# A change to a kernel

A Trainium2 kernel in raw Bass. Each change is traced through the code before it is run; then its result is given, and at the end why.

## The inputs

From the reference program:

~~~python
kernel_name = 'mk_adaln_attn_ffn_d2_seqx_r8_88fc5b'
~~~

The reference program's inputs, by name, type and shape:

~~~text
x: float32 [32, 32, 128]
itok_B_0_8: int32 [32]
itok_B_2_61: int32 [32]
itok_B_0_2: int32 [32]
L0_cond_W1: float32 [10, 128, 32]
L0_cond_b1: float32 [10, 32]
L0_cond_W2: float32 [10, 32, 128]
L0_cond_b2: float32 [10, 128]
L0_cond_gamma: float32 [10, 128]
L0_cond_beta: float32 [10, 128]
L0_attn_Wq: float32 [128, 128]
L0_attn_bq: float32 [128]
L0_attn_Wk: float32 [128, 128]
L0_attn_bk: float32 [128]
L0_attn_Wv: float32 [128, 128]
L0_attn_bv: float32 [128]
L0_attn_Wo: float32 [128, 128]
L0_attn_bo: float32 [128]
L0_cond2_weight: float32 [64, 128, 128]
L0_cond2_bias: float32 [64, 128]
L0_ffn_W1: float32 [128, 512]
L0_ffn_b1: float32 [512]
L0_ffn_A1: float32 [3, 128, 8]
L0_ffn_B1: float32 [3, 8, 512]
L0_ffn_R1: float32 [128, 3]
L0_ffn_W2: float32 [512, 128]
L0_ffn_b2: float32 [128]
L0_ffn_A2: float32 [3, 512, 8]
L0_ffn_B2: float32 [3, 8, 128]
L0_ffn_R2: float32 [512, 3]
L1_cond_expert_wi: float32 [4, 128, 512]
L1_cond_expert_wo: float32 [4, 512, 128]
L1_cond_share_wi: float32 [3, 128, 512]
L1_cond_share_wo: float32 [3, 512, 128]
L1_cond_gate_vecs: float32 [3, 4]
L1_cond_gate_w1: float32 [512, 128]
L1_cond_gate_w2: float32 [128, 4]
L1_attn_Wq: float32 [8, 128, 128]
L1_attn_bq: float32 [8, 128]
L1_attn_Wk: float32 [8, 128, 128]
L1_attn_bk: float32 [8, 128]
L1_attn_Wv: float32 [8, 128, 128]
L1_attn_bv: float32 [8, 128]
L1_attn_Wo: float32 [8, 128, 128]
L1_attn_bo: float32 [8, 128]
L1_attn_ln1_s: float32 [8, 128]
L1_attn_ln1_b: float32 [8, 128]
L1_attn_W1: float32 [8, 128, 512]
L1_attn_b1: float32 [8, 512]
L1_attn_W2: float32 [8, 512, 128]
L1_attn_b2: float32 [8, 128]
L1_attn_ln2_s: float32 [8, 128]
L1_attn_ln2_b: float32 [8, 128]
L1_cond2_wi: float32 [5, 128, 512]
L1_cond2_wo: float32 [5, 512, 128]
L1_cond2_swi: float32 [2, 128, 512]
L1_cond2_swo: float32 [2, 512, 128]
L1_cond2_g1: float32 [384, 128]
L1_cond2_g2: float32 [128, 3]
L1_ffn_q_node_w: float32 [15, 128]
L1_ffn_q_node_b: float32 [15]
L1_ffn_q_w1: float32 [16, 128, 64]
L1_ffn_q_b1: float32 [16, 64]
L1_ffn_q_w2: float32 [16, 64, 128]
L1_ffn_q_b2: float32 [16, 128]
L1_ffn_k_node_w: float32 [15, 128]
L1_ffn_k_node_b: float32 [15]
L1_ffn_k_w1: float32 [16, 128, 64]
L1_ffn_k_b1: float32 [16, 64]
L1_ffn_k_w2: float32 [16, 64, 128]
L1_ffn_k_b2: float32 [16, 128]
L1_ffn_v_node_w: float32 [15, 128]
L1_ffn_v_node_b: float32 [15]
L1_ffn_v_w1: float32 [16, 128, 64]
L1_ffn_v_b1: float32 [16, 64]
L1_ffn_v_w2: float32 [16, 64, 128]
L1_ffn_v_b2: float32 [16, 128]
~~~

## The kernel

This version passes the check below. Parts that the changes do not touch are left out, as marked.

~~~python
from contextlib import ExitStack
import numpy as np
import concourse.bass as bass
from concourse import mybir
F32 = mybir.dt.float32
BF16 = mybir.dt.bfloat16
F32R = mybir.dt.float32r
I32 = mybir.dt.int32
ALU = mybir.AluOpType
ACT = mybir.ActivationFunctionType
AX_X = mybir.AxisListType.X
P = 128
B, S, D = 32, 32, 128
HALVES = (0, 1)
HB = B // 2
HT = HB * S
TILES = HT // P
# ... lines 18 to 20 left out
HEADS, HD = 16, 8
QUAD = 32
HPQ = QUAD // HD
HG = HEADS // HPQ
GB = 4
NG = HB // GB
CATS = 64
FF = 512
FC = FF // P
ME, MR = 3, 8
MER = ME * MR
L1E, L1S = 4, 3
TYPES = 3
L2S = 2
LAYERS = 8
TREES, LEAVES, LEAFW = 3, 16, 64
NODES = LEAVES - 1
# ... lines 38 to 41 left out
LV = 7 + FC
V_BQ, V_BK, V_BV, V_S1, V_B1, V_S2, V_B2, V_FF = range(8)
R_LEAF = LV * LAYERS
# ... lines 45 to 57 stand in the diff
    k[:, K_IOTA] = p
    for c in range(LCH):
# ... lines 60 to 70 left out
    for h in range(HEADS):
        ang = np.concatenate([h * inv, h * inv])
        for d in range(HD):
            row = h * HD + d
            rot[row, row] = np.cos(ang[d])
            rot[row, row + 1 if d % 2 == 0 else row - 1] = -np.sin(ang[d]) if d % 2 == 0 else np.sin(ang[d])
    k[:, K_ROPEQ:K_ROPEQ + P] = rot.T / np.sqrt(HD)
# ... lines 78 to 93 stand in the diff
        self.eng, self.sem, self.n, self.base = eng, sem, 0, None
    def step(self, ins):
        ins.then_inc(self.sem, 1)
        self.n += 1
    def sync(self):
        self.eng.wait_ge(self.sem, self.n if self.base is None else self.base + self.n)
    def link(self, ins):
        self.step(ins)
        self.sync()
# ... lines 103 to 109 left out
def network(nc, I, konst, out):
    ctx = ExitStack()
    with ctx:
        def sb(name, shape, dt=F32):
            return ctx.enter_context(nc.sbuf_tensor(name, shape, dt))
        kc = sb("kc", [P, K_END])
        ident, rope_q, rope_k = (kc[:, k:k + P] for k in (K_IDENT, K_ROPEQ, K_ROPEK))
        vmask = kc[:, K_VMASK:K_VMASK + P]
        rows0 = sb("rows0", [R_END0, P])
        cols0 = sb("cols0", [P, R_END0])
        rows = sb("rows", [P, P])
        cols = sb("cols", [P, P])
        ids = sb("ids", [P, 3, B], I32)
        idf = sb("idf", [P, 3, B])
        ones = sb("ones", [1, P])
# ... lines 125 to 130 left out
        type_mask = sb("type_mask", [P, TYPES, B])
# ... lines 132 to 147 left out
        NE1 = L1S + L1E
        gate1 = sb("gate1", [P, L1S + 1, D])
        gate2 = sb("gate2", [P, L1S + 1])
        gate1b = sb("gate1b", [P, L2S + 1, D])
        gate2b = sb("gate2b", [P, L2S + 1])
        gvec = sb("gvec", [TYPES, 3, L1E])
        gred = sb("gred", [TYPES, 4])
        type_coef = sb("type_coef", [P, L1E, B])
        wl = [sb(f"wl{s}", [P, 4 * D + 2 * FF]) for s in range(2)]
        vl = [sb(f"vl{s}", [P, LV]) for s in range(2)]
        bias3 = sb("bias3", [3, 2 * LAYERS, D], BF16)
# ... lines 159 to 166 stand in the diff
        xt = [sb(f"xt{n}", [P, 2, TILES, D]) for n in range(2)]
        cf = sb("cf", [P, 2, HT])
# ... lines 169 to 174 left out
        small = sb("small", [P, 2, 64])
        small2 = sb("small2", [P, 2, 64])
# ... lines 177 to 187 stand in the diff
            def sb_once(name, shape):
                return once.enter_context(nc.sbuf_tensor(name, shape, F32))
            big = sb_once("big", [P, B * D])
# ... lines 191 to 193 left out
            arena = sb_once("arena", [P, NE1, 2, FF])
# ... lines 195 to 210 left out
        ps = [ctx.enter_context(nc.psum_tensor(f"ps{h}", [P, BANKS, HT], F32)) for h in HALVES]
# ... lines 212 to 215 left out
        S_ = Sems()
        names = """ld_rb p_rb p_own ld_const ld_ids ld_x ld_rows0 ld_rows ld_a1 ld_a ld_b ld_cat ld_c ld_d ld_gv ld_e ld_f0 ld_f1 ld_g ld_h st_out
            dve k_mem p_mm p_mmc p_keyb p_hot
            p_gw
# ... lines 220 to 230 stand in the diff
        def w_tree(t):
            w = tree_v[:, :] if t == 2 else big[:, t * 2 * LFC * P:(t + 1) * 2 * LFC * P]
            return w.rearrange("p (a c n) -> p a c n", a=2, c=LFC)
        def tok(h, i):
            return slice(i * P, (i + 1) * P)
        def z(h, n, k=1):
            return Z[h][:, n, :] if k == 1 else Z[h][:, n:n + k, :]
        def by_batch(ap):
            return ap.rearrange("p (b s) -> p b s", s=S)
        def row_part(n):
            return row_parts[:, n * 2 * LAYERS * D:(n + 1) * 2 * LAYERS * D]
        def spread(ap, n):
            return ap.unsqueeze(len(ap.shape)).to_broadcast([*ap.shape, n])
# ... lines 244 to 247 left out
        def norm_count(l, h, n):
            first = isinstance(l, int) and l == 0
            last = isinstance(l, int) and l == LAYERS - 1
# ... lines 251 to 271 left out
        def _(sp):
            def load(dst, src, sem):
# ... lines 274 to 280 stand in the diff
                load(ids[:, n, :], row(name).to_broadcast([P, B]), "ld_ids")
            sp.wait_ge(S_["k_mem"], 3)
# ... lines 283 to 330 left out
            load(w2f[:, :, :], I["L0_ffn_W2"].rearrange("(c p) n -> p c n", p=P), "ld_d")
            def load_ffns(wi, wo, n, at, sem):
                load(arena[:, at:at + n, 0, :], I[wi][0:n].rearrange("e d f -> d e f"), sem)
# ... lines 334 to 341 stand in the diff
                one = bass.ds(l, 1)
                for n, q in enumerate("qkvo"):
# ... lines 344 to 354 left out
            sp.wait_ge(S_["p_mmc"], PREP["cols"])
            for s in range(2):
                load_layer(s, s)
# ... lines 358 to 377 stand in the diff
                    load_layer(it * 2 + (2 + s), s)
            for h in HALVES:
                sp.wait_ge(S_["h_fin"], h + 1)
# ... lines 381 to 384 left out
        def _(pool):
# ... lines 386 to 388 left out
            nc.gpsimd.memset(ones[:, :], 1.0).then_inc(S_["k_mem"], 1)
# ... lines 390 to 400 left out
            for n in range(2 * NG):
# ... lines 402 to 406 left out
                src = cf[:, h][:, g * GB * S:(g + 1) * GB * S].rearrange("p (b s) -> p b s", s=S)
# ... lines 408 to 413 left out
            def split_weights(k, ffns):
                for f in ffns:
                    if f >= 2:
                        pool.wait_ge(S_[k + "_acc"], 2 * (f - 1))
                    split(arena[:, f].rearrange("p a n -> p (a n)"), lambda part: w_part(f, part), k + "_w")
            pool.wait_ge(S_["b_ctx"], 2)
            pool.wait_ge(S_["ld_e"], 16 * (4 + L1S + L1E))
# ... lines 421 to 429 left out
            last = LAYERS - 1
            for h, n in ((1, 0), (0, 1)):
                root(norm_count(last, h, n) + 2, h)
            pool.wait_ge(S_["ld_g"], 16 * (4 + L2S + TYPES))
# ... lines 434 to 440 stand in the diff
                pool.wait_ge(S_["g_out"], h + 1)
                split(cf[:, h], lambda part: (xn_r, xf_r)[part][:, h], "h_xl")
        @block.scalar
        def _(act):
            def copy(dst, src, sem):
# ... lines 446 to 451 stand in the diff
            act.wait_ge(S_["p_mm"], PREP["cols0"])
            copy(cols0[:, :], ps[0][:, 0, 0:R_END0], "p_mmc")
            for c in range(LCH):
                m = min(P, LANGS * ADIM - c * P)
                for h in HALVES:
                    act.wait_ge(S_["a_hid"], 2 * c + h + 1)
                    nc.scalar.activation(z(h, c)[0:m, :], ps[h][0:m, c, :], ACT.Relu,
                                         bias=cols0[0:m, R_ADAPT + c:R_ADAPT + c + 1]).then_inc(S_["a_relu"], 1)
            act.wait_ge(S_["p_mm"], PREP["watt"])
            copy(w_att[:, :, :].rearrange("p a n -> p (a n)"), ps[1][:, 0, :], "p_mmc")
            act.wait_ge(S_["p_mm"], PREP["rope"])
            copy(rope_bias[:, :], ps[0][:, 1, 0:2], "p_mmc")
            act.wait_ge(S_["p_mm"], PREP["bat"])
            copy(batch_cols[:, :, :].rearrange("p a b -> p (a b)"), ps[0][:, 2, 0:3 * B], "p_mmc")
            act.wait_ge(S_["p_mm"], PREP["cols"])
# ... lines 467 to 489 left out
            def mixture(r):
                for h in HALVES:
                    act.wait_ge(S_["d_z"], 2 * (2 * r + h) + 1)
                    nc.scalar.activation(logit[:, h], logit[:, h], ACT.Exp).then_inc(S_["d_e"], 1)
# ... lines 494 to 498 left out
            nc.scalar.activation(gvec[:, 1, :], gvec[:, 1, :], ACT.Exp, scale=10.0,
                                 accum_out=gred[:, 1:2]).then_inc(S_["p_gw"], 1)
            for c in range(FC):
                for h in HALVES:
                    act.wait_ge(S_["d_hid"], 2 * c + h + 1)
                    nc.scalar.activation(z(h, c), ps[h][:, c % 3, :], ACT.Relu).then_inc(S_["d_relu"], 1)
            mixture(1)
            act.wait_ge(S_["p_mm"], PREP["coef"])
            copy(type_coef[:, :, :].rearrange("p e b -> p (e b)"), ps[0][:, 2, 0:L1E * B], "p_mmc")
# ... lines 508 to 533 stand in the diff
            def feature_maps(l, h, s):
                nc.scalar.preload_act_table_set("natural_log_exp_and_others")
                for bank, bias, dst, sem in ((2, V_BK, 6, "f_k"), (0, V_BQ, 4, "f_q")):
                    act.wait_ge(S_[sem], l * 2 + (h + 1))
                    nc.scalar.activation(z(h, dst), ps[h][:, bank, :], ACT.Exp, bias=col(bias, s)).then_inc(S_["f_exp"], 1)
# ... lines 539 to 541 left out
            def ratio(l, h):
# ... lines 543 to 546 left out
                nc.scalar.activation(z(h, 10), z(h, 10), ACT.Exp, scale=-1.0).then_inc(S_["f_ratio"], 1)
# ... lines 548 to 550 left out
            def affine(l, h, s):
                act.wait_ge(S_["f_tr"], norm_count(l, h, 0))
                linear(cf[:, h], ps[h][:, 1, :], col(V_B1, s), col(V_S1, s)).then_inc(S_["f_x"], 1)
            def gelu_h(l, h, s, chunks):
                for c in chunks:
                    act.wait_ge(S_["f_w1"], l * (2 * FC) + (h * FC + c + 1))
                    nc.scalar.activation(z(h, c), ps[h][:, FFN_BANK[c], :], ACT.Gelu_apprx_tanh,
                                         bias=col(V_FF + c, s)).then_inc(S_["f_h"], 1)
# ... lines 559 to 584 left out
            last = LAYERS - 1
            segment(last, 1, 1, last, 0, 1)
# ... lines 587 to 604 stand in the diff
                    act.wait_ge(S_["h_hid"], 2 * n + h + 1)
                    if n >= 3:
# ... lines 607 to 614 stand in the diff
                        act.wait_ge(S_["h_acc"], 2 * g + h + 1)
                        copy(z(h, g), ps[h][:, 2 + g % 2, :], "h_accc")
            for h in HALVES:
                act.wait_ge(S_["h_sub"], h + 1)
                nc.scalar.activation(z(h, 3)[:, 0:HT // 4], z(h, 3)[:, 0:HT // 4], ACT.Exp,
                                     scale=float(1.0 / np.sqrt(D))).then_inc(S_["h_exp"], 1)
        @block.vector
        def _(dve):
# ... lines 623 to 625 left out
            dve.wait_ge(S_["ld_const"], 16)
# ... lines 627 to 631 left out
            V.tensor_scalar(cat_hot[:, :], idf[:, 1, :], iota, None, ALU.is_equal).then_inc(S_["p_hot"], 1)
            V.tensor_scalar(type_hot[:, :], idf[:, 2, :], iota, None, ALU.is_equal).then_inc(S_["p_hot"], 1)
# ... lines 634 to 699 left out
            def scores(n):
                h, g = n % 2, n // 2
                dve.wait_ge(S_["b_sc"], n + 1)
                sc = ps[h][:, (3, 0)[g % 2], :]
# ... lines 704 to 728 left out
            def mixture(r):
                zr = [ps[h][:, (1, 0)[r], :].rearrange("p (i k) -> p i k", i=TILES) for h in HALVES]
                for h in HALVES:
# ... lines 732 to 742 left out
                    V.tensor_tensor(zg[:, h, :, 0:MER].rearrange("p i (e r) -> p i e r", e=ME),
                                    zr[h][:, :, 0:MER].rearrange("p i (e r) -> p i e r", e=ME),
                                    spread(logit[:, h], MR), ALU.mult).then_inc(S_["d_z"], 1)
# ... lines 746 to 749 left out
            V.tensor_scalar(gvec[:, 1, :], gvec[:, 0, :], gred[:, 0:1], None, ALU.subtract).then_inc(S_["p_gw"], 1)
# ... lines 751 to 754 left out
            V.tensor_copy(gwide[:, :, :], spread(gvec[:, 2, :], P)).then_inc(S_["p_gw"], 1)
# ... lines 756 to 758 left out
                residual(h, ps[h][:, 1, :], xt[1], xt[0], "d_res")
            def x_rest(k, copied, bank):
                for h in HALVES:
# ... lines 762 to 812 stand in the diff
                ksum, kv = small[:, h, 0:HB], small[:, h, HB:2 * HB]
                dve.wait_ge(S_["f_exp"], l * 4 + (2 * h + 1))
                own.link(V.tensor_scalar(z(h, 6), z(h, 6), 1.0, 1.0, ALU.min, ALU.subtract))
# ... lines 816 to 863 left out
            lead = own.n
# ... lines 865 to 872 left out
            last = LAYERS - 1
# ... lines 874 to 876 left out
            norm_scale(last, 1, 1)
            affine(last, 1, 1)
            for h in HALVES:
# ... lines 880 to 897 stand in the diff
                    dve.wait_ge(S_["h_lbc"], 2 * t + h + 1)
                    dve.wait_ge(S_["h_relu"], 2 * n + h + 1)
                    V.scalar_tensor_tensor(z(h, 8 + n % 3), z(h, 12 + t), kc[:, K_LEAF + c:K_LEAF + c + 1], z(h, 4 + n % 3),
                                           ALU.is_equal, ALU.mult).then_inc(S_["h_mask"], 1)
            for h in HALVES:
                own.step(V.memset(z(h, 12), 0.0))
            for h in HALVES:
                dve.wait_ge(S_["h_s"], h + 1)
                sc = grouped(ps[h][:, 0, 0:TILES * S])
                own.link(V.tensor_reduce(small[:, h, 0:TILES], sc, AX_X, ALU.max))
                V.tensor_tensor(grouped(z(h, 3)[:, 0:TILES * S]), sc, spread(small[:, h, 0:TILES], S), ALU.subtract
                                ).then_inc(S_["h_sub"], 1)
            for h in HALVES:
                dve.wait_ge(S_["h_exp"], h + 1)
# ... lines 912 to 926 left out
        def _(pe):
            T = nc.tensor
            def turn(dst, srcs, sem, n=P, m=P):
                for i, s in enumerate(srcs):
                    ins = T.transpose(dst[:, i * P:(i + 1) * P], s, ident)
                ins.then_inc(S_[sem], 1)
            def keep_warm(n, bank):
                for _ in range(n):
                    T.matmul(bank, filler[:, :].to_broadcast([P, P]), filler[:, :].to_broadcast([P, HT]), start=True, stop=True)
# ... lines 936 to 968 left out
            for h in HALVES:
                pe.wait_ge(S_["a_mask"], 2 * (LCH - 1) + h + 1)
                for i in range(TILES):
                    dst = ps[h][:, 3, tok(h, i)]
# ... lines 973 to 1010 left out
            def context(n):
# ... lines 1012 to 1014 left out
                for b in range(GB):
                    for q in range(HG):
                        r = slice(q * QUAD, (q + 1) * QUAD)
                        at = (b * HG + q) * S
# ... lines 1019 to 1030 left out
            for h in HALVES:
                pe.wait_ge(S_["b_ctxc"], h + 1)
                for i in range(TILES):
                    dst = ps[h][:, 2, tok(h, i)]
# ... lines 1035 to 1060 left out
            for c in range(FC):
                for h in HALVES:
# ... lines 1063 to 1066 left out
                    dst = ps[h][:, c % 3, :]
# ... lines 1068 to 1070 left out
            for h in HALVES:
                pe.wait_ge(S_["d_relu"], 2 * (FC - 1) + h + 1)
# ... lines 1073 to 1078 left out
            for h in HALVES:
                pe.wait_ge(S_["d_ztc"], 2 + h + 1)
                for i in range(TILES):
                    dst = ps[h][:, 1, tok(h, i)]
# ... lines 1083 to 1087 left out
            for e in range(L1E):
                ins = T.matmul(ps[0][:, 2, e * B:(e + 1) * B], gwide[:, e, :], type_hot[0:TYPES, :], start=True, stop=True)
            ins.then_inc(S_["p_mm"], 1)
# ... lines 1091 to 1098 stand in the diff
                        pe.wait_ge(S_[k + "_w"], f + 1)
                    for h in HALVES:
# ... lines 1101 to 1108 left out
                def output(n):
                    f, c = items[n]
# ... lines 1111 to 1120 stand in the diff
                        if c == FC - 1:
                            ins.then_inc(S_[k + "_acc"], 1)
# ... lines 1123 to 1154 stand in the diff
                turn(ps[h][:, 3, :], [cf[:, h][:, tok(h, i)] for i in range(TILES)], "f_ft")
            def project(l, h, s, n):
                T.matmul(ps[h][:, (0, 2, 1)[n], :], wl[s][:, n * D:(n + 1) * D], cf[:, h], start=True, stop=True
# ... lines 1158 to 1169 left out
            def turns(l, h, n):
# ... lines 1171 to 1236 left out
            last = LAYERS - 1
# ... lines 1238 to 1242 left out
            ffn_in(last, 1, 1, (2, 3))
            turns_back(last, 1, 0)
            turns_back(last, 0, 1)
# ... lines 1246 to 1284 stand in the diff
                    for m, (a, b) in enumerate(CROSS):
                        ins = T.matmul(ps[h][:, n % 2, :], tree_part(t, a)[:, c * P:(c + 1) * P], (xn_r, xf_r)[b][:, h],
                                       start=(m == 0), stop=(m == 2))
                    ins.then_inc(S_["h_hid"], 1)
            def leaf_output(n):
                t, c = divmod(n, LFC)
                r = slice(t * QUAD, t * QUAD + LEAVES)
                for h in HALVES:
# ... lines 1293 to 1300 stand in the diff
                    hm = z(h, 8 + n % 3)
                    if t < 2:
                        ins = T.matmul(bank, w_tree(t)[:, 1, c, :], hm, start=(c == 0), stop=False)
# ... lines 1304 to 1313 left out
                    if c == LFC - 1:
                        ins.then_inc(S_["h_acc"], 1)
# ... lines 1316 to 1323 stand in the diff
                pe.wait_ge(S_["h_accc"], 2 + h + 1)
                for b in range(HB):
# ... lines 1326 to 1329 left out
                ins.then_inc(S_["h_s"], 1)
            for h in HALVES:
                pe.wait_ge(S_["h_pt"], h + 1)
                pe.wait_ge(S_["h_accc"], 4 + h + 1)
# ... lines 1334 to 1336 left out
                ins.then_inc(S_["h_o"], 1)
def kernel(**inputs):
# ... lines 1339 to 1348 left out
    konst = nc.dram_tensor("shape_constants", k.shape, F32, kind="ExternalInput").ap()
# ... lines 1350 to 1353 left out
~~~

## The check

Each version is built for the chip and then run in the instruction-level simulator with its race detector on. The run must end, and the outputs must be finite and agree with the reference within bounds. A version can fail by a data race, a semaphore race, a deadlock, NaN or inf, wrong values, a read of memory that it has not written, or a refusal by the build. The simulator fills memory that was never written with NaN and refuses most reads of bytes that still belong to an earlier tile.

## Change 1, to the kernel above

~~~diff
--- before.py
+++ after.py
@@ -45,13 +45,12 @@
 R_ADAPT = 0
 R_L0Q, R_L0K, R_L0V = LCH, LCH + 1, LCH + 2
 R_END0 = R_L0V + 1
-PREP = {"cols0": 1, "watt": 2, "rope": 3, "bat": 4, "cols": 5, "coef": 6, "node": 7, "path": 8}
+PREP = {"cols0": 1, "watt": 2, "rope": 3, "bat": 4, "cols": 5, "coef": 6, "node": 7}
 CROSS = ((0, 0), (0, 1), (1, 0))
 FFN_BANK = (0, 2, 1, 0)
 K_IOTA, K_LANG, K_HEAD, K_LEAF, K_SLOT, K_BAND = 0, 1, 4, 8, 16, 18
 K_IDENT, K_ROPEQ, K_ROPEK, K_VMASK = 32, 32 + P, 32 + 2 * P, 32 + 3 * P
-K_GOAL, K_PATH = 32 + 4 * P, 33 + 4 * P
-K_END = K_PATH + TREES * QUAD
+K_END = 32 + 4 * P
 def shape_constants():
     k = np.zeros((P, K_END), np.float32)
     p = np.arange(P)
@@ -78,16 +77,6 @@
     k[:, K_ROPEK:K_ROPEK + P] = rot.T
     for f in range(P):
         k[:, K_VMASK + f] = p // QUAD == (f % QUAD) // HD
-    k[:, K_GOAL] = LEAVES
-    depth = LEAVES.bit_length() - 1
-    for t in range(TREES):
-        for leaf in range(LEAVES):
-            turns = [leaf >> (depth - 1 - n) & 1 for n in range(depth)]
-            node = 0
-            for right in turns:
-                k[t * LEAVES + node, K_PATH + t * QUAD + leaf] = 1.0 if right else -1.0
-                node = 2 * node + 1 + right
-            k[t * QUAD + leaf, K_GOAL] = sum(turns)
     return k
 class Chain:
     def __init__(self, eng, sem):
@@ -159,8 +148,7 @@
         rl = [sb(f"rl{s}", [3, 2, D], BF16) for s in range(2)]
         node_rows = sb("node_rows", [TREES * LEAVES, D])
         node_t = sb("node_t", [P, TREES * LEAVES])
-        node_bias = sb("node_bias", [TREES * LEAVES, 1])
-        path = sb("path", [TREES * LEAVES, TREES * QUAD], BF16)
+        node_bias = sb("node_bias", [1, TREES * LEAVES])
         leaf_b2 = sb("leaf_b2", [TREES * QUAD, D])
         leaf_val = sb("leaf_val", [P, P], BF16)
         filler = sb("filler", [P, 1], BF16)
@@ -177,11 +165,17 @@
         logit = sb("logit", [P, 2, TILES, ME])
         zg = sb("zg", [P, 2, TILES, QUAD])
         zgt = sb("zgt", [QUAD, 2, HT])
-        gsm = sb("gsm", [HB, 2, 16])
-        gwb = sb("gwb", [HB, 2, 4, P])
-        gcol = sb("gcol", [P, 2, 4, HB])
-        grel = sb("grel", [P, 2, HB])
-        dec = sb("dec", [TREES * LEAVES, 2, HT], BF16)
+        gx = sb("gx", [P, B])
+        gh = sb("gh", [P, FC * B])
+        gy = sb("gy", [P, B])
+        grel = sb("grel", [P, B])
+        gate2w = sb("gate2w", [P, 4, P])
+        gsm = sb("gsm", [P, 3, B])
+        gexp = sb("gexp", [P, 4, B])
+        gcol = sb("gcol", [P, 4, B])
+        dec = sb("dec", [P, 2, TILES * TREES, LEAVES])
+        reach = sb("reach", [P, 2, TILES * TREES, 16])
+        sel = sb("sel", [P, 2, TILES, TREES, QUAD])
         selt = sb("selt", [TREES * QUAD, 2, HT])
         selb = sb("selb", [TREES * QUAD, 2, HT], BF16)
         with ExitStack() as once:
@@ -220,11 +214,11 @@
             x_tr x_f a_hid a_relu a_mask a_out a_tr a_cond var rstd xn
             b_qk b_k b_rep b_qe b_vr b_vx b_sc b_sub b_exp b_pt b_ctx b_ctxc b_out b_res b_tr b_xf
             c_mm c_out d_r1 d_z d_e d_zt d_ztc d_hid d_relu d_r2 d_out d_res d_tr d_xf
-            e_xl e_w e_hid e_hi e_lo e_acc e_accc e_accd e_sum e_g1 e_g1c e_g2 e_ge e_gw e_gb e_gbc e_out
+            e_xl e_w e_hid e_hi e_lo e_acc e_accc e_accd e_gx e_p1 e_p1c e_p2 e_p2c e_sum e_g1 e_g1c e_g2 e_gw e_gl e_ge e_out
             f_q f_k f_v f_vb f_exp f_ln f_den f_ratio f_u f_o f_og f_tr f_x f_y f_ft f_w1 f_h f_w2 f_w2g
             g_res g_tr g_xf
-            g_xl g_w g_hid g_hi g_lo g_acc g_accc g_accd g_sum g_g1 g_g1c g_g2 g_ge g_gw g_gb g_gbc g_out
-            ld_n h_w h_xl h_sc h_dec h_cnt h_stc h_stb h_lb h_lbc h_hid h_relu h_mask h_acc h_accc h_s h_sub h_exp h_pt h_o h_fin"""
+            g_xl g_w g_hid g_hi g_lo g_acc g_accc g_accd g_gx g_p1 g_p1c g_p2 g_p2c g_sum g_g1 g_g1c g_g2 g_gw g_gl g_ge g_out
+            h_w h_xl h_sc h_sel h_st h_stc h_stb h_lb h_lbc h_hid h_relu h_mask h_acc h_accc h_s h_sub h_exp h_pt h_o h_fin"""
         for n in names.split():
             S_[n]
         block = ctx.enter_context(nc.Block())
@@ -274,7 +268,7 @@
                 sp.dma_start(dst, src).then_inc(S_[sem], 16)
             def row(name):
                 return I[name].rearrange("(a n) -> a n", a=1)
-            load(kc[:, 0:K_GOAL], konst[:, 0:K_GOAL], "ld_const")
+            load(kc[:, :], konst, "ld_const")
             load(xt[0][:, :, :, :].rearrange("p h i d -> p (h i) d"),
                  I["x"].rearrange("b s d -> (b s) d").rearrange("(n p) d -> p n d", p=P), "ld_x")
             for n, name in enumerate(("itok_B_0_8", "itok_B_2_61", "itok_B_0_2")):
@@ -334,8 +328,8 @@
                 for e in range(n):
                     load(arena[:, at + e, 1, :].rearrange("p (c n) -> p c n", c=FC),
                          I[wo][e].rearrange("(c p) n -> p c n", p=P), sem)
-            load_ffns("L1_cond_share_wi", "L1_cond_share_wo", L1S, 0, "ld_e")
-            load_ffns("L1_cond_expert_wi", "L1_cond_expert_wo", L1E, L1S, "ld_e")
+            load_ffns("L1_cond_expert_wi", "L1_cond_expert_wo", L1E, 0, "ld_e")
+            load_ffns("L1_cond_share_wi", "L1_cond_share_wo", L1S, L1E, "ld_e")
             load(gate1[:, :, :], I["L1_cond_gate_w1"].rearrange("(c p) n -> p c n", p=P), "ld_e")
             load(gate2[:, :], I["L1_cond_gate_w2"], "ld_e")
             def load_layer(l, s):
@@ -358,20 +352,18 @@
             load(gate1b[:, :, :], I["L1_cond2_g1"].rearrange("(c p) n -> p c n", p=P), "ld_g")
             load(gate2b[:, :], I["L1_cond2_g2"], "ld_g")
             sp.wait_ge(S_["dve"], 2)
-            load(kc[:, K_GOAL:K_END], konst[:, K_GOAL:K_END], "ld_n")
             for t, q in enumerate("qkv"):
-                load(node_rows[t * LEAVES:t * LEAVES + NODES, :], I[f"L1_ffn_{q}_node_w"], "ld_n")
-                load(node_bias[t * LEAVES:t * LEAVES + NODES, 0:1],
-                     I[f"L1_ffn_{q}_node_b"].rearrange("(n a) -> n a", a=1), "ld_n")
-                load(leaf_b2[t * QUAD:t * QUAD + LEAVES, :], I[f"L1_ffn_{q}_b2"], "ld_n")
+                load(node_rows[t * LEAVES:t * LEAVES + NODES, :], I[f"L1_ffn_{q}_node_w"], "ld_h")
+                load(node_bias[0:1, t * LEAVES:t * LEAVES + NODES], row(f"L1_ffn_{q}_node_b"), "ld_h")
+                load(leaf_b2[t * QUAD:t * QUAD + LEAVES, :], I[f"L1_ffn_{q}_b2"], "ld_h")
             sp.wait_ge(S_["c_mm"], 2)
             for t, q in enumerate("qkv"):
                 load(w_tree(t)[:, 0].rearrange("p c (a n) -> p (c a) n", a=P // LEAFW),
                      I[f"L1_ffn_{q}_w1"].rearrange("l d n -> d l n"), "ld_h")
                 load(w_tree(t)[:, 1], I[f"L1_ffn_{q}_w2"].rearrange("(c a) n d -> (a n) c d", a=P // LEAFW), "ld_h")
             sp.wait_ge(S_["e_acc"], 2 * NE1)
-            load_ffns("L1_cond2_swi", "L1_cond2_swo", L2S, 0, "ld_g")
-            load_ffns("L1_cond2_wi", "L1_cond2_wo", TYPES, L2S, "ld_g")
+            load_ffns("L1_cond2_wi", "L1_cond2_wo", TYPES, 0, "ld_g")
+            load_ffns("L1_cond2_swi", "L1_cond2_swo", L2S, TYPES, "ld_g")
             with sp.Fori(0, LAYERS // 2 - 1) as it:
                 for s in range(2):
                     sp.wait_ge(S_["f_y"], it * 4 + (2 * s + 2))
@@ -434,7 +426,7 @@
             split_weights("g", range(1))
             root(norm_count(last, 1, 1) + 2, 1)
             split_weights("g", range(1, L2S + TYPES))
-            pool.wait_ge(S_["ld_h"], 16 * 2 * TREES)
+            pool.wait_ge(S_["ld_h"], 16 * 15)
             for t in range(TREES):
                 split(w_tree(t)[:, 0].rearrange("p c n -> p (c n)"), lambda part: tree_part(t, part), "h_w")
             for h in HALVES:
@@ -446,6 +438,10 @@
                 nc.scalar.activation(dst, src, ACT.Copy).then_inc(S_[sem], 1)
             def linear(dst, src, bias, scale=1.0):
                 return nc.scalar.activation(dst, src, ACT.Identity, bias=bias, scale=scale)
+            def first_tokens(k, bank):
+                for h in HALVES:
+                    nc.scalar.activation(gx[:, h * HB:(h + 1) * HB], by_batch(ps[h][:, bank, :])[:, :, 0], ACT.Copy
+                                         ).then_inc(S_[k + "_gx"], 1)
             for h in HALVES:
                 act.wait_ge(S_["x_tr"], h + 1)
                 copy(xf[:, h], ps[h][:, 3, :], "x_f")
@@ -508,26 +504,30 @@
             for h in HALVES:
                 act.wait_ge(S_["d_tr"], h + 1)
                 copy(x_part(h, 0), ps[h][:, 3, :], "d_xf")
+            first_tokens("e", 3)
             def experts(k, n_ffns, shares):
+                lead, last = n_ffns - shares, n_ffns - 1
                 for n, (f, c) in enumerate(ffn_items(n_ffns)):
+                    if (f, c) == (last, 2):
+                        act.wait_ge(S_[k + "_g1"], 1)
+                        nc.scalar.activation(grel[:, :], ps[0][:, 3, 0:B], ACT.Relu).then_inc(S_[k + "_g1c"], 1)
                     for h in HALVES:
                         act.wait_ge(S_[k + "_hid"], 2 * n + h + 1)
                         nc.scalar.activation(hidden_part(h, n, 0), ps[h][:, n % 2, :], ACT.Relu).then_inc(S_[k + "_hi"], 1)
-                    if c == 0 and 0 < f <= shares:
+                    if n == 1:
+                        act.wait_ge(S_[k + "_p1"], 1)
+                        nc.scalar.activation(gh[:, :], ps[0][:, 3, 0:FC * B], ACT.Relu).then_inc(S_[k + "_p1c"], 1)
+                    if n == 3:
+                        act.wait_ge(S_[k + "_p2"], 1)
+                        copy(gy[:, :], ps[0][:, 3, FC * B - B:FC * B], k + "_p2c")
+                    if (f, c) == (last, 2):
+                        act.wait_ge(S_[k + "_gl"], 1)
+                        nc.scalar.activation(gexp[:, 0:shares + 1, :], gexp[:, 0:shares + 1, :], ACT.Exp
+                                             ).then_inc(S_[k + "_ge"], 1)
+                    if c == 0 and f > lead:
                         for h in HALVES:
                             act.wait_ge(S_[k + "_acc"], 2 * (f - 1) + h + 1)
-                            copy(z(h, f - 1), ps[h][:, 2 + (f - 1) % 2, :], k + "_accc")
-                for h in HALVES:
-                    act.wait_ge(S_[k + "_g1"], h + 1)
-                    nc.scalar.activation(grel[:, h], ps[h][:, 0, 0:HB], ACT.Relu).then_inc(S_[k + "_g1c"], 1)
-                for h in HALVES:
-                    act.wait_ge(S_[k + "_g2"], 2 * h + 2)
-                    nc.scalar.activation(gsm[:, h, 4:5 + shares], ps[h][0:HB, 1, 0:shares + 1], ACT.Exp,
-                                         bias=gsm[:, h, 8:9], accum_out=gsm[:, h, 9:10]).then_inc(S_[k + "_ge"], 1)
-                for h in HALVES:
-                    act.wait_ge(S_[k + "_gb"], h + 1)
-                    copy(gcol[:, h, 0:shares + 1, :].rearrange("p a b -> p (a b)"),
-                         ps[h][:, 2, 0:(shares + 1) * HB], k + "_gbc")
+                            copy(z(h, f - 1 - lead), ps[h][:, 2 + (f - 1) % 2, :], k + "_accc")
             experts("e", NE1, L1S)
             def col(r, s):
                 return vl[s][:, r:r + 1]
@@ -587,18 +587,21 @@
             affine(last, 1, 1)
             gelu_h(last, 1, 1, range(FC))
             gelu_f(last, 1)
-            act.wait_ge(S_["p_mm"], PREP["node"])
-            copy(node_t[:, :], ps[0][:, 0, 0:TREES * LEAVES], "p_mmc")
-            act.wait_ge(S_["ld_n"], 16 * (1 + 3 * TREES))
-            copy(path[:, :], kc[0:TREES * LEAVES, K_PATH:K_END], "p_mmc")
+            nc.scalar.preload_act_table_set("natural_log_exp_and_others")
             for h in HALVES:
                 act.wait_ge(S_["g_tr"], h + 1)
                 copy(x_part(h, 0), ps[h][:, 2, :], "g_xf")
+            first_tokens("g", 2)
             experts("g", L2S + TYPES, L2S)
-            def leaf_number(t):
+            act.wait_ge(S_["p_mm"], PREP["node"])
+            copy(node_t[:, :], ps[1][:, 1, 0:TREES * LEAVES], "p_mmc")
+            for h in HALVES:
+                act.wait_ge(S_["h_st"], h + 1)
+                copy(selt[:, h], ps[h][0:TREES * QUAD, 3, :], "h_stc")
+            for t in range(TREES):
                 for h in HALVES:
                     act.wait_ge(S_["h_lb"], 2 * t + h + 1)
-                    copy(z(h, 12 + t), ps[h][:, 3, :], "h_lbc")
+                    copy(z(h, 12 + t), ps[h][:, t, :], "h_lbc")
             for n in range(TREES * LFC):
                 t, c = divmod(n, LFC)
                 for h in HALVES:
@@ -607,8 +610,6 @@
                         act.wait_ge(S_["h_mask"], 2 * (n - 3) + h + 1)
                     nc.scalar.activation(z(h, 4 + n % 3), ps[h][:, n % 2, :], ACT.Relu,
                                          bias=cols[:, R_LEAF + n:R_LEAF + n + 1]).then_inc(S_["h_relu"], 1)
-                if n < TREES:
-                    leaf_number(n)
                 if n % LFC == 1 and t > 0 or n == TREES * LFC - 1:
                     g = t if n == TREES * LFC - 1 else t - 1
                     for h in HALVES:
@@ -762,51 +763,64 @@
                     dve.wait_ge(S_[copied], h + 1)
                     V.tensor_tensor(x_part(h, 1), ps[h][:, bank, :], x_part(h, 0), ALU.subtract).then_inc(S_[k + "_xl"], 1)
             x_rest("e", "d_xf", 3)
-            def experts(k, n_ffns, shares, coef):
+            def experts(k, n_ffns, shares, coef, second):
+                lead, last, m = n_ffns - shares, n_ffns - 1, shares + 1
                 def weigh(e):
                     for h in HALVES:
-                        total, g = z(h, shares), shares + e
+                        total = z(h, shares)
                         product = total if e == 0 else yt[:, h].rearrange("p i d -> p (i d)")
-                        dve.wait_ge(S_[k + "_acc"], 2 * g + h + 1)
-                        V.tensor_tensor(by_batch(product), by_batch(ps[h][:, 2 + g % 2, :]),
+                        dve.wait_ge(S_[k + "_acc"], 2 * e + h + 1)
+                        V.tensor_tensor(by_batch(product), by_batch(ps[h][:, 2 + e % 2, :]),
                                         spread(coef[:, e, h * HB:(h + 1) * HB], S), ALU.mult).then_inc(S_[k + "_accd"], 1)
                         if e > 0:
                             dve.wait_ge(S_[k + "_accd"], 2 * e + h + 1)
                             ins = V.tensor_tensor(total, total, product, ALU.add)
-                            if g == n_ffns - 1:
+                            if e == lead - 1:
                                 ins.then_inc(S_[k + "_sum"], 1)
                             else:
                                 own.step(ins)
                     own.sync()
+                def gates():
+                    logits = ps[0][:, 3, B:B + m * B].rearrange("p (j b) -> p j b", j=m)
+                    ge = gexp[:, 0:m, :]
+                    dve.wait_ge(S_[k + "_g2"], 1)
+                    own.link(V.tensor_reduce(gsm[:, 0, :], logits.rearrange("p j b -> p b j"), AX_X, ALU.max))
+                    V.tensor_tensor(ge, logits, gsm[:, 0:1, :].to_broadcast([P, m, B]), ALU.subtract
+                                    ).then_inc(S_[k + "_gl"], 1)
+                    dve.wait_ge(S_[k + "_ge"], 1)
+                    own.link(V.tensor_reduce(gsm[:, 1, :], ge.rearrange("p j b -> p b j"), AX_X, ALU.add))
+                    own.link(V.reciprocal(gsm[:, 2, :], gsm[:, 1, :]))
+                    own.link(V.tensor_tensor(gcol[:, 0:m, :], ge, gsm[:, 2:3, :].to_broadcast([P, m, B]), ALU.mult))
+                def gate(h, j):
+                    return spread(gcol[:, j, h * HB:(h + 1) * HB], S)
+                def gated(h):
+                    for j in range(m - 1):
+                        g = shares if j == 0 else j - 1
+                        own.step(V.tensor_tensor(by_batch(z(h, g)), by_batch(z(h, g)), gate(h, j), ALU.mult))
+                    own.sync()
+                    for j in range(1, m - 1):
+                        own.link(V.tensor_tensor(z(h, shares), z(h, shares), z(h, j - 1), ALU.add))
                 for n, (f, c) in enumerate(ffn_items(n_ffns)):
                     for h in HALVES:
                         dve.wait_ge(S_[k + "_hi"], 2 * n + h + 1)
                         V.scalar_tensor_tensor(hidden_part(h, n, 1), ps[h][:, n % 2, :], 0.0, hidden_part(h, n, 0),
                                                ALU.max, ALU.subtract).then_inc(S_[k + "_lo"], 1)
-                    if c == 0 and f > shares:
-                        weigh(f - 1 - shares)
-                weigh(n_ffns - 1 - shares)
-                m = shares + 1
-                for h in HALVES:
-                    dve.wait_ge(S_[k + "_g2"], 2 * h + 1)
-                    V.tensor_reduce(gsm[:, h, 8:9], ps[h][0:HB, 1, 0:m], AX_X, ALU.max, negate=True
-                                    ).then_inc(S_[k + "_g2"], 1)
-                for h in HALVES:
-                    dve.wait_ge(S_[k + "_ge"], h + 1)
-                    own.link(V.reciprocal(gsm[:, h, 10:11], gsm[:, h, 9:10]))
-                    own.link(V.tensor_scalar(gsm[:, h, 0:m], gsm[:, h, 4:4 + m], gsm[:, h, 10:11], None, ALU.mult))
-                    V.tensor_copy(gwb[:, h, 0:m, :], spread(gsm[:, h, 0:m], P)).then_inc(S_[k + "_gw"], 1)
-                for h in HALVES:
-                    dve.wait_ge(S_[k + "_gbc"], h + 1)
-                    for j in range(m):
-                        g = shares if j == 0 else j - 1
-                        own.step(V.tensor_tensor(by_batch(z(h, g)), by_batch(z(h, g)), spread(gcol[:, h, j, :], S), ALU.mult))
-                    own.sync()
-                    for j in range(1, m - 1):
-                        own.link(V.tensor_tensor(z(h, 0), z(h, 0), z(h, j), ALU.add))
-                    V.tensor_tensor(cf[:, h], z(h, 0), z(h, m - 1), ALU.add).then_inc(S_[k + "_out"], 1)
+                    if n == 0:
+                        V.tensor_copy(gate2w[:, 0:m, :], spread(second[:, 0:m], P)).then_inc(S_[k + "_gw"], 1)
+                    if c == 0 and 0 < f <= lead:
+                        weigh(f - 1)
+                    if (f, c) == (last, 2):
+                        gates()
+                for h in HALVES:
+                    gated(h)
+                for h in HALVES:
+                    dve.wait_ge(S_[k + "_acc"], 2 * last + h + 1)
+                    own.link(V.tensor_tensor(by_batch(z(h, shares - 1)), by_batch(ps[h][:, 2 + last % 2, :]), gate(h, shares),
+                                             ALU.mult))
+                    V.tensor_tensor(cf[:, h], z(h, shares), z(h, shares - 1), ALU.add).then_inc(S_[k + "_out"], 1)
             dve.wait_ge(S_["p_mmc"], PREP["coef"])
-            experts("e", NE1, L1S, type_coef)
+            dve.wait_ge(S_["ld_e"], 16 * (4 + L1S + L1E))
+            experts("e", NE1, L1S, type_coef, gate2)
             def col(r, s):
                 return vl[s][:, r:r + 1]
             def keys(l, h, s):
@@ -880,18 +894,36 @@
                 dve.wait_ge(S_["f_ft"], norm_count(last, h, 1) + 2)
                 residual(h, ps[h][:, 3, :], xt[0], xt[1], "g_res")
             x_rest("g", "g_xf", 2)
-            experts("g", L2S + TYPES, L2S, type_mask)
+            dve.wait_ge(S_["ld_g"], 16 * (4 + L2S + TYPES))
+            experts("g", L2S + TYPES, L2S, type_mask, gate2b)
+            own.step(V.memset(sel[:, :, :, :, :], 0.0))
             for h in HALVES:
                 dve.wait_ge(S_["h_sc"], h + 1)
-                V.tensor_scalar(dec[:, h], ps[h][0:TREES * LEAVES, 3, :], node_bias[:, 0:1], 0.0, ALU.add, ALU.is_ge
-                                ).then_inc(S_["h_dec"], 1)
-            for h in HALVES:
-                dve.wait_ge(S_["h_cnt"], h + 1)
-                V.tensor_scalar(selb[:, h], ps[h][0:TREES * QUAD, 2, :], kc[0:TREES * QUAD, K_GOAL:K_GOAL + 1], None,
-                                ALU.is_equal).then_inc(S_["h_stb"], 1)
-            for h in HALVES:
-                dve.wait_ge(S_["h_stb"], h + 1)
-                V.tensor_copy(selt[:, h], selb[:, h]).then_inc(S_["h_stc"], 1)
+                sc = ps[h][:, 0, 0:TILES * 64].rearrange("p (i k) -> p i k", i=TILES)[:, :, 0:TREES * LEAVES]
+                d = dec[:, h]
+                own.link(V.tensor_scalar(d.rearrange("p (i t) k -> p i (t k)", i=TILES), sc, 0.0, None, ALU.is_ge))
+                r = reach[:, h]
+                own.step(V.tensor_copy(r[:, :, 1], d[:, :, 0]))
+                own.link(V.tensor_scalar(r[:, :, 0], d[:, :, 0], -1.0, 1.0, ALU.mult, ALU.add))
+                at, new, first = 0, 2, 1
+                while first < NODES:
+                    k = first + 1
+                    src = r[:, :, at:at + k]
+                    if 2 * k == LEAVES:
+                        dst = sel[:, h].rearrange("p i t k -> p (i t) k")[:, :, 0:LEAVES]
+                    else:
+                        dst = r[:, :, new:new + 2 * k]
+                    pair = dst.rearrange("p n (k two) -> p n k two", two=2)
+                    own.link(V.tensor_tensor(pair[:, :, :, 1], src, d[:, :, first:first + k], ALU.mult))
+                    ins = V.tensor_tensor(pair[:, :, :, 0], src, pair[:, :, :, 1], ALU.subtract)
+                    if 2 * k == LEAVES:
+                        ins.then_inc(S_["h_sel"], 1)
+                    else:
+                        own.link(ins)
+                    at, new, first = new, new + 2 * k, first + k
+            for h in HALVES:
+                dve.wait_ge(S_["h_stc"], h + 1)
+                V.tensor_copy(selb[:, h], selt[:, h]).then_inc(S_["h_stb"], 1)
             for n in range(TREES * LFC):
                 t, c = divmod(n, LFC)
                 for h in HALVES:
@@ -1091,8 +1123,38 @@
             for h in HALVES:
                 pe.wait_ge(S_["d_res"], h + 1)
                 turn(ps[h][:, 3, :], [xt[0][:, h, i, :] for i in range(TILES)], "d_tr")
-            def experts(k, n_ffns, shares, g1, g2):
+            def experts(k, n_ffns, shares, g1):
                 items = ffn_items(n_ffns)
+                lead, last = n_ffns - shares, n_ffns - 1
+                def first_hidden():
+                    pe.wait_ge(S_[k + "_gx"], 2)
+                    for c in range(FC):
+                        ins = T.matmul(ps[0][:, 3, c * B:(c + 1) * B], arena[:, last, 0, c * P:(c + 1) * P], gx[:, :],
+                                       start=True, stop=True)
+                    ins.then_inc(S_[k + "_p1"], 1)
+                def first_output():
+                    pe.wait_ge(S_[k + "_p1c"], 1)
+                    for c in range(FC):
+                        ins = T.matmul(ps[0][:, 3, FC * B - B:FC * B], arena[:, last, 1, c * P:(c + 1) * P],
+                                       gh[:, c * B:(c + 1) * B], start=(c == 0), stop=(c == FC - 1))
+                    ins.then_inc(S_[k + "_p2"], 1)
+                def gate_hidden():
+                    pe.wait_ge(S_[k + "_sum"], 2)
+                    pe.wait_ge(S_[k + "_accc"], 2 * (shares - 1))
+                    pe.wait_ge(S_[k + "_p2c"], 1)
+                    for h in HALVES:
+                        at = slice(h * HB, (h + 1) * HB)
+                        for j in range(shares + 1):
+                            g = shares if j == 0 else j - 1
+                            y = gy[:, at] if j == shares else by_batch(z(h, g))[:, :, 0]
+                            ins = T.matmul(ps[0][:, 3, at], g1[:, j, :], y, start=(j == 0), stop=(j == shares))
+                    ins.then_inc(S_[k + "_g1"], 1)
+                def gate_logits():
+                    pe.wait_ge(S_[k + "_g1c"], 1)
+                    pe.wait_ge(S_[k + "_gw"], 1)
+                    for j in range(shares + 1):
+                        ins = T.matmul(ps[0][:, 3, (j + 1) * B:(j + 2) * B], gate2w[:, j, :], grel[:, :], start=True, stop=True)
+                    ins.then_inc(S_[k + "_g2"], 1)
                 def hidden(n):
                     f, c = items[n]
                     if c == 0:
@@ -1111,10 +1173,10 @@
                     for h in HALVES:
                         pe.wait_ge(S_[k + "_lo"], 2 * n + h + 1)
                         if c == 0 and f >= 2:
-                            if f - 2 < shares:
-                                pe.wait_ge(S_[k + "_accc"], 2 * (f - 2) + h + 1)
+                            if f - 2 < lead:
+                                pe.wait_ge(S_[k + "_accd"], 2 * (f - 2) + h + 1)
                             else:
-                                pe.wait_ge(S_[k + "_accd"], 2 * (f - 2 - shares) + h + 1)
+                                pe.wait_ge(S_[k + "_accc"], 2 * (f - 2 - lead) + h + 1)
                         for m, (a, b) in enumerate(CROSS):
                             ins = T.matmul(ps[h][:, 2 + f % 2, :], w_part(f, a)[:, FF + c * P:FF + (c + 1) * P],
                                            hidden_part(h, n, b), start=(c == 0 and m == 0), stop=(c == FC - 1 and m == 2))
@@ -1123,32 +1185,21 @@
                 for n in range(len(items) + 1):
                     if n < len(items):
                         hidden(n)
+                    if n == 1:
+                        first_hidden()
+                    if n == 3:
+                        first_output()
+                    if n == len(items) - 2:
+                        gate_logits()
                     if n >= 1:
+                        if n == 5:
+                            pe.wait_ge(S_[k + "_p2c"], 1)
                         output(n - 1)
-                for h in HALVES:
-                    pe.wait_ge(S_[k + "_accc"], 2 * (shares - 1) + h + 1)
-                    pe.wait_ge(S_[k + "_sum"], h + 1)
-                    for j in range(shares + 1):
-                        g = shares if j == 0 else j - 1
-                        ins = T.matmul(ps[h][:, 0, 0:HB], g1[:, j, :], by_batch(z(h, g))[:, :, 0],
-                                       start=(j == 0), stop=(j == shares))
-                    ins.then_inc(S_[k + "_g1"], 1)
-                for h in HALVES:
-                    pe.wait_ge(S_[k + "_g1c"], h + 1)
-                    if h == 1:
-                        pe.wait_ge(S_[k + "_g2"], 2)
-                    T.matmul(ps[h][0:HB, 1, 0:shares + 1], grel[:, h], g2[:, :], start=True, stop=True
-                             ).then_inc(S_[k + "_g2"], 1)
-                keep_warm(6, ps[0][:, 3, :])
-                for h in HALVES:
-                    pe.wait_ge(S_[k + "_gw"], h + 1)
-                    for j in range(shares + 1):
-                        ins = T.matmul(ps[h][:, 2, j * HB:(j + 1) * HB], gwb[:, h, j, :], ident[0:HB, 0:HB],
-                                       start=True, stop=True)
-                    ins.then_inc(S_[k + "_gb"], 1)
+                    if n == len(items) - 3:
+                        gate_hidden()
             pe.wait_ge(S_["ld_e"], 16 * (4 + L1S + L1E))
             pe.wait_ge(S_["p_mmc"], PREP["coef"])
-            experts("e", NE1, L1S, gate1, gate2)
+            experts("e", NE1, L1S, gate1)
             for h in HALVES:
                 keep_warm(12, ps[0][:, 1, :])
                 pe.wait_ge(S_["e_out"], h + 1)
@@ -1246,39 +1297,42 @@
             ffn_out(last, 1, 1, (0, 1, 2, 3))
             turns(last, 1, 1)
             turns_back(last, 1, 1)
-            pe.wait_ge(S_["ld_n"], 16 * (1 + 3 * TREES))
-            T.transpose(ps[0][:, 0, 0:TREES * LEAVES], node_rows[:, :], ident[0:TREES * LEAVES, 0:TREES * LEAVES]
-                        ).then_inc(S_["p_mm"], 1)
             for h in HALVES:
                 pe.wait_ge(S_["g_res"], h + 1)
                 turn(ps[h][:, 2, :], [xt[1][:, h, i, :] for i in range(TILES)], "g_tr")
             pe.wait_ge(S_["ld_g"], 16 * (4 + L2S + TYPES))
-            pe.wait_ge(S_["p_mmc"], PREP["path"])
-            experts("g", L2S + TYPES, L2S, gate1b, gate2b)
-            pe.wait_ge(S_["ld_h"], 16 * 2 * TREES)
+            experts("g", L2S + TYPES, L2S, gate1b)
+            pe.wait_ge(S_["ld_h"], 16 * 15)
+            pe.wait_ge(S_["g_out"], 1)
+            T.transpose(ps[1][:, 1, 0:TREES * LEAVES], node_rows[:, :], ident[0:TREES * LEAVES, 0:TREES * LEAVES]
+                        ).then_inc(S_["p_mm"], 1)
+            pe.wait_ge(S_["p_mmc"], PREP["node"])
             keep_warm(8, ps[0][:, 1, :])
             for h in HALVES:
                 pe.wait_ge(S_["g_out"], h + 1)
-                T.matmul(ps[h][0:TREES * LEAVES, 3, :], node_t[:, :], cf[:, h], start=True, stop=True
-                         ).then_inc(S_["h_sc"], 1)
-            for h in HALVES:
-                pe.wait_ge(S_["h_dec"], h + 1)
-                T.matmul(ps[h][0:TREES * QUAD, 2, :], path[:, :], dec[:, h], start=True, stop=True
-                         ).then_inc(S_["h_cnt"], 1)
-            def leaf_number(t):
+                for i in range(TILES):
+                    dst = ps[h][:, 0, i * 64:i * 64 + TREES * LEAVES]
+                    T.matmul(dst, cf[:, h][:, tok(h, i)], node_t[:, :], start=True, stop=False)
+                    ins = T.matmul(dst, ones[:, :], node_bias[:, :], start=False, stop=True)
+                ins.then_inc(S_["h_sc"], 1)
+            keep_warm(16, ps[0][:, 1, :])
+            for h in HALVES:
+                pe.wait_ge(S_["h_sel"], h + 1)
+                turn(ps[h][0:TREES * QUAD, 3, :],
+                     [sel[:, h, i].rearrange("p t k -> p (t k)") for i in range(TILES)], "h_st")
+            for t in range(TREES):
                 r = slice(t * QUAD, t * QUAD + LEAVES)
                 for h in HALVES:
-                    if t == 0:
-                        pe.wait_ge(S_["h_stb"], h + 1)
-                    else:
-                        pe.wait_ge(S_["h_lbc"], 2 * (t - 1) + h + 1)
-                    T.matmul(ps[h][:, 3, :], leaf_val[r, :], selb[r, h], start=True, stop=True).then_inc(S_["h_lb"], 1)
+                    pe.wait_ge(S_["h_stb"], h + 1)
+                    T.matmul(ps[h][:, t, :], leaf_val[r, :], selb[r, h], start=True, stop=True).then_inc(S_["h_lb"], 1)
             def leaf_hidden(n):
                 t, c = divmod(n, LFC)
                 if c == 0:
                     pe.wait_ge(S_["h_w"], t + 1)
                 for h in HALVES:
-                    if n >= 2:
+                    if n < 2:
+                        pe.wait_ge(S_["h_lbc"], 2 * TREES - 1 + h)
+                    else:
                         pe.wait_ge(S_["h_relu"], 2 * (n - 2) + h + 1)
                     if n == 0:
                         pe.wait_ge(S_["h_xl"], h + 1)
@@ -1293,8 +1347,6 @@
                     bank = ps[h][:, 2 + t % 2, :]
                     if c == 0:
                         pe.wait_ge(S_["h_stc"], h + 1)
-                        if t == 1:
-                            pe.wait_ge(S_["h_lbc"], 2 * (TREES - 1) + h + 1)
                         if t == 2:
                             pe.wait_ge(S_["h_accc"], h + 1)
                     pe.wait_ge(S_["h_mask"], 2 * n + h + 1)
@@ -1316,8 +1368,6 @@
             for n in range(TREES * LFC + 1):
                 if n < TREES * LFC:
                     leaf_hidden(n)
-                if n < TREES:
-                    leaf_number(n)
                 if n >= 1:
                     leaf_output(n - 1)
             for h in HALVES:
~~~

### Trace

1. The diff in order.
- Constants: PREP loses "path"; K_GOAL and K_PATH go; K_END = 544.
- SBUF: `node_bias` becomes [1,48]; `path`, `gwb` go; `gx`, `gh`, `gy`, `gate2w`, `gexp`, `reach`, `sel` come; `gsm`, `gcol`, `grel`, `dec` change shape.
- Semaphores: `_gx _p1 _p1c _p2 _p2c _gl`, `h_sel`, `h_st` come; `_gb _gbc`, `ld_n`, `h_dec`, `h_cnt` go.
- SP: one `kc` load; experts before shares in `arena`; node loads move to `ld_h`.
- Pool: waits `ld_h` 16*15.
- ACT: `first_tokens`, gate work inside `experts`, `selt` and leaf-number copies.
- DVE: experts weighed first, `gates`, `gated`, tree descent in `dec`/`reach`/`sel`.
- PE: `first_hidden`, `first_output`, `gate_hidden`, `gate_logits` in ps[0] bank 3; node scores token-major in bank 0; turns in bank 3; leaf numbers in banks 0, 1, 2.

2. Load counts. `ld_h`: 3 trees × 3 small loads + 3 × 2 weights = 15, so 16*15 is the full total. `ld_e`: (1+4)+(1+3)+2 = 11 = 4+3+4. `ld_g`: (1+3)+(1+2)+2 = 9 = 4+2+3. Every wait takes the total, so no partial DMA count is relied on.

3. Who writes column 15 of each tree in `node_bias` and row 15 in `node_rows`? The loads write 15 of 16. SP waits `dve` 2 first, and the initialising lines are left out. The old compare read all 48 entries of `node_bias`, so that initialisation must cover the whole buffer; a whole-buffer memset fits the new shape too. The printed lines show no fault.

4. ps[0] bank 3 in "e" (28 items, lead 4, last 6). Could `first_hidden` destroy an accumulation? Output f=0 uses bank 2; f=1 uses bank 3 from item 4, issued at n=5 after `pe.wait_ge(S_[k + "_p2c"], 1)`. `first_hidden` at n=1 waits `_gx` 2, `first_output` at n=3 waits `_p1c`. It overwrites columns 96:128 only after `gh` was copied. Closed. In "g", `g_tr` sits in bank 2, which output(0) overwrites at n=1 after the same `_gx` wait. Bank 3's last reader there is the residual, whose `g_res` PE has waited for.

5. Late gates in "e". At n=25 PE issues hidden(25), output(24), `gate_hidden`. f=6 accumulates in bank 2; f=5 in bank 3 was copied: `_accc` reaches 4 = 2*(3-1). `_sum` 2 comes from weigh(3) at item (4,0). "g": 20 items, lead 3, last 4 also in bank 2; `_accc` 2 for f=3 in bank 3. The h=1 `start=True` clears bits, but half 0's group has finished, and data stay, as the Trainium skill's PSUM page states.

6. Deadlock around item (last,2)? PE: `gate_hidden` increments `_g1`; hidden(26); `gate_logits` waits `_g1c`. ACT at 26: waits `_g1`, relu into `grel`, then hi(26), then `_gl`. DVE: lo(26) after hi(26), then waits `_g2` from `gate_logits`, gives `_gl`; ACT exp gives `_ge`; DVE goes on. `_gw` was given at item 0. Nothing earlier depends on something later. Item 1: ACT does hi(1), then waits `_p1`, already issued before output(0). No cycle.

7. Output bank waits. f=2..5 in "e" wait `_accd` 2*(f-2)+h+1; f=6 waits `_accc` index 0. In "g" f=4 waits `_accd` 5+h, given by weigh(2). weigh(e) reads bank 2+e%2 while PE is in the other.

8. Gate values. `gate2w[:, j, :]` as stationary repeats the column, so each partition holds logit (j,b) at columns 32+32j. Chunk 0 is the expert sum, chunks 1..shares-1 are z(h,0).., chunk `shares` is `gy`, computed from the first tokens with `arena[:, last]`, the last share. Softmax reads one PSUM tensor per DVE instruction. `gated` for "e": z3, z0, z1 scaled, sync, z3 += z0 and z1; then z2 = bank 2 × gate 3 and `cf` = z3+z2. "g": z2, z0, then z1. All shares appear once. ACT's z0 and z1 reach DVE through `_accc`, `_g1`, `_g2`.

9. Reuse between "e" and "g". ACT rewrites `gx`, `gh`, `gy`, `grel` after having waited `e_p1`, `e_p2`, `e_gl`; DVE rewrites `gate2w` after `e_g2`. SP reloads `arena` after `e_acc` 14, later than `first_output`. The new DVE reads of `gate2` and `gate2b` have added load waits. Closed.

10. Two engines in one bank. ACT runs `d_xf` copies of ps[0] and ps[1] bank 3, then `first_tokens("e", 3)` rereads ps[0] bank 3. DVE's `x_rest` reads ps[0] bank 3 once `d_xf` ≥ 1. Nothing orders these two reads; "g" repeats it in bank 2. The PSUM page counts ScalarE-read with VectorE-read as a collision on silicon. No bytes are written, so no value can change in a race of memory contents. Whether the detector counts two reads as a bank conflict is not shown. This stays the open risk.

11. Node scores. The transpose into ps[1] bank 1 waits `g_out` 1; item 19's readers finished, as output(19) waits both `_lo`. ACT copies `node_t`, and PE waits `p_mmc` 7. Scores: [128 tokens,48] at columns 64i plus a K=1 product with `ones`; both operands are fp32 and legal. DVE views 4×64 and takes 48.

12. Descent. r[0:2] with d 1..2 → r[2:6]; with d 3..6 → r[6:14]; k=8 with d 7..14 → `sel[..0:16]`. `first` = 15 ends it; `reach` 16 suffices. Right child is the odd slot, matching 2n+2. Each dependent instruction follows `own.link`, which also covers the `sel` memset; `h_sel` is on the last subtract. Columns 16..31 are zero.

13. Leaf numbers. Turns give [96,128] into bank 3; ACT fills `selt`, DVE `selb`. t=0 rewrites bank 0 after `h_stb`, which follows the score read. Bank 2's last read precedes `g_out`. `h_lbc` ends at 5 for h=0 and 6 for h=1: `2 * TREES - 1 + h` is exact before hidden writes banks 0 and 1, and also protects bank 2 for output t=0. Bank 3 is freed by `h_stc`. The engine order has no cycle.

14. Space: added 10688 bytes against 7496 removed, 3192 more per partition; the total cannot be formed from the printed lines.

15. Weighing. Orders, counts and arithmetic close. The riskiest new access is the PE write of ps[0] bank 3 amid the accumulations, closed by the `_p2c` wait at n=5 and `_accc` in `gate_hidden`. The unordered read pair of step 10 is the remaining doubt, with space behind it. The forecast is a pass.

Verdict before the run: it passes the check (chance of passing: 77 in 100).

### Result

The version failed with a data race.

~~~text
PsumBankConflict: PSUM bank conflict (core 0): DVE READ(ps0) and the earlier Activation READ(ps0) both use PSUM bank 3, partitions 0-31, and nothing orders them: the earlier instruction is Activation instruction #86 and engine DVE is only synchronized with Activation instructions through #84.
Prior Instruction I-606 : ACT Activation out=[dt.float32@gx_set:[[32, 128], [1, 16]]] in=[dt.float32@ps0_set+1536:[[2048, 128], [32, 16]], 0, 1, 0] func=ActivationFunctionType.Copy  update:S[e_gx]++1
Current Instruction I-1555 : DVE TensorTensor wait:S[d_xf]>=1 out=[dt.float32r@zr0_set+5632:[[6144, 128], [1, 512]]] in=[dt.float32@ps0_set+1536:[[2048, 128], [1, 512]], dt.float32r@zr0_set+4096:[[6144, 128], [1, 512]]] op=AluOpType.subtract  update:S[e_xl]++1
~~~

## Trying a fix

Step 10 found this pair: `gx` copy I-606 and `x_rest` subtraction I-1555 both read `ps0` bank 3, synchronized only through #84, against #86. Waiting on `_gx` in `x_rest` orders both halves, and mends the same slip in bank 2 of "g".

~~~diff
--- before.py
+++ after.py
@@ -762,4 +762,5 @@
                 for h in HALVES:
                     dve.wait_ge(S_[copied], h + 1)
+                    dve.wait_ge(S_[k + "_gx"], h + 1)
                     V.tensor_tensor(x_part(h, 1), ps[h][:, bank, :], x_part(h, 0), ALU.subtract).then_inc(S_[k + "_xl"], 1)
             x_rest("e", "d_xf", 3)
~~~

Each half's token copy gives `_gx` count h+1, so DVE reads the bank only after ACT's second read. `first_tokens` runs right after the two ACT copies and waits for nothing from `x_rest`, so no cycle arises. No space is added. The remaining risk is a fault that this early message hid: the initialisation of `node_bias` in left-out lines, or a later bank pair. The other printed bank readers have PE between them, so a pass is likely. Chance of passing: 80 in 100.

The patched version passed the check.

The run confirms that the `_gx` wait orders the reads; the patched version was not run on a chip. It is a cure, keeping `first_tokens` on ACT. It gives up the overlap of DVE's subtraction on a half with the token copy of that same half. The "g" pair was never run unmended. In the forecast, "The other printed bank readers have PE between them" is false: ACT's `_hi` read and DVE's `_lo` read share a bank, ordered directly by `_hi`.

## Why change 1 failed

The rule is in the message and on the Trainium skill's PSUM page: two engines in one bank and quadrant at once collide, reads against reads included. Before the change, ACT's last read of the bank was the copy that `dve.wait_ge(S_[copied], h + 1)` waits for, so that one wait was enough.

A chip would be exposed too: that page measured ScalarE-read with VectorE-read raising `PSUM_COLLISION`, with mostly wrong data for the readers.

The trace in hindsight. Step 10 found the very pair: "Nothing orders these two reads". It then left it as an open risk and step 15 forecast a pass. The check's text does not name bank conflicts; the result reports this one as a data race, and the PSUM page that step 10 itself cites counts read against read. Step 15 ranked an access already closed by `_p2c` as the riskiest, while step 9, whose argument on the reuse of `gx` holds, did not look at the bank `gx` is read from.

The words "no value can change" in step 10 are limited there to "a race of memory contents" and do not carry to the chip: by that page, colliding readers mostly get wrong data. Step 10 also names only `ps[0]` for the unordered pair in "e"; the second half has the same pair in `ps[1]`. The counts in step 2 (15, 11, 9) and step 13 (`h_lbc` 5 and 6) recount correctly, and so do step 14's sums. The remark in step 10 that "g" repeats the pair in bank 2 is right, and the patched version orders both.

To carry over. When a change adds a second ScalarE read of a PSUM bank after the copy whose semaphore releases VectorE, check that something orders the new read and VectorE's read, directly or through another engine, whichever comes first. Two reads by different engines in one bank and quadrant that nothing orders are a conflict even though neither writes.
